# A change to a kernel

A Trainium2 kernel in raw Bass. Each change is traced through the code before it is run; then its result is given, and at the end why.

## The inputs

From the reference program:

~~~python
kernel_name = 'mk_perceiver_d2_seqx_r4_52f1ef'
~~~

The reference program's inputs, by name, type and shape:

~~~text
x: float32 [8, 64, 256]
ctx_1024: float32 [8, 1024, 256]
mask_BxSxS2_bk0: bool [8, 64, 1024]
L0_xattn_Wq: float32 [256, 256]
L0_xattn_Wkv: float32 [512, 256]
L0_xattn_Wo: float32 [256, 256]
L0_xattn_nbias: float32 [1]
L0_attn_W_B: float32 [256, 256]
L0_attn_b_B: float32 [256]
L0_attn_W_C: float32 [256, 256]
L0_attn_b_C: float32 [256]
L0_attn_W_dt1: float32 [256, 64]
L0_attn_b_dt1: float32 [64]
L0_attn_W_dt2: float32 [64, 256]
L0_attn_b_dt2: float32 [256]
L0_attn_omega_base: float32 [256]
L0_attn_D: float32 [256]
L0_attn_W_out: float32 [256, 256]
L0_attn_b_out: float32 [256]
L0_ffn_q_w: float32 [256, 256]
L0_ffn_q_b: float32 [256]
L0_ffn_k_w: float32 [256, 128]
L0_ffn_k_b: float32 [128]
L0_ffn_v_w: float32 [256, 128]
L0_ffn_v_b: float32 [128]
L0_ffn_o_w: float32 [256, 256]
L0_ffn_o_b: float32 [256]
L0_ffn_router_w: float32 [256, 8]
L0_ffn_router_b: float32 [8]
L0_ffn_w1: float32 [8, 256, 512]
L0_ffn_b1: float32 [8, 512]
L0_ffn_w2: float32 [8, 512, 256]
L0_ffn_b2: float32 [8, 256]
L1_xattn_w_q: float32 [256, 1024]
L1_xattn_w_k: float32 [256, 1024]
L1_xattn_w_v: float32 [256, 1024]
L1_xattn_w_o: float32 [1024, 256]
L1_attn_Wq: float32 [256, 512]
L1_attn_bq: float32 [512]
L1_attn_Wk: float32 [256, 512]
L1_attn_bk: float32 [512]
L1_attn_Wv: float32 [256, 512]
L1_attn_bv: float32 [512]
L1_attn_Wo: float32 [512, 256]
L1_attn_bo: float32 [256]
L1_attn_alpha: float32 [8, 64]
L1_attn_aug_param: float32 [1, 8, 64]
L1_attn_ln_scale: float32 [256]
L1_attn_ln_bias: float32 [256]
L1_ffn_Wg: float32 [256, 8]
L1_ffn_bg: float32 [8]
L1_ffn_W1: float32 [8, 256, 1024]
L1_ffn_b1: float32 [8, 1024]
L1_ffn_W2: float32 [8, 1024, 256]
L1_ffn_b2: float32 [8, 256]
~~~

## The kernel

This version passes the check below. Parts that the changes do not touch are left out, as marked.

~~~python
import concourse.bass as bass
from concourse import mybir
from contextlib import ExitStack
F32 = mybir.dt.float32
F32R = mybir.dt.float32r
BF16 = mybir.dt.bfloat16
U8 = mybir.dt.uint8
ALU = mybir.AluOpType
ACT = mybir.ActivationFunctionType
AX = mybir.AxisListType.X
P = 128
B, T, D = 8, 64, 256
NT = B * T
TT = NT // P
DC = D // P
S = 1024
KT = S // P
E = 8
LN_EPS = 1e-5
MAGIC = 12582912.0
def bc(ap, axis, n):
    v = ap.unsqueeze(axis)
    shape = list(v.shape)
    shape[axis] = n
    return v.broadcast_to(shape)
# ... lines 26 to 35 left out
    def step(ins, wait=True):
        count[0] += 1
        ins.then_inc(sem, 1)
        if wait:
            engine.wait_ge(sem, count[0])
    return step
class Core:
# ... lines 43 to 45 left out
        self.xn = self.sb("xn", [P, TT, D])
        self.xnT = self.sb("xnT", [P, DC, NT])
        self.ident = self.sb("ident", [P, P])
        self.stats = self.sb("stats", [P, TT, 6])
        self.meanvar = self.sb("meanvar", [P, TT, 2])
        self.vareps = self.sb("vareps", [P, TT])
        self.std = self.sb("std", [P, TT])
        self.rstd = self.sb("rstd", [P, TT])
        self.newton = self.sb("newton", [P, TT])
        self.psum = ctx.enter_context(nc.psum_tensor("ps", [P, 4096], F32))
        self.ps = [self.psum[:, 1024 * i:1024 * i + 1024] for i in range(4)]
    def sb(self, name, shape, dt=F32, ctx=None):
        return (ctx or self.ctx).enter_context(self.nc.sbuf_tensor(name, shape, dt))
    def sem(self, name):
        s = self.nc.alloc_semaphore(name=name)
        self.sems.append(s)
        return s
# ... lines 63 to 65 left out
    def warm(self, bank, count):
        for _ in range(count):
            self.nc.tensor.matmul(self.bank(bank)[:, 0:P], self.ident[:], self.ident[:], start=True, stop=True)
    def bank(self, i):
        return self.ps[i // 2][:, 512 * (i % 2):512 * (i % 2) + 512]
class Norm:
    def __init__(self, core, tag):
        self.c = core
        self.var = core.sem(tag + "_ln_var")
        self.std = core.sem(tag + "_ln_std")
        self.xn = core.sem(tag + "_xn_ready")
        self.xnT_psum = core.sem(tag + "_xnT_psum")
        self.xnT = core.sem(tag + "_xnT_ready")
    def vector_stats(self, step, src, first=0):
        c, nc = self.c, self.c.nc
        for j in range(first, TT):
            step(nc.vector.bn_stats(c.stats[:, j, :], src[:, j, :]), j == TT - 1)
        for j in range(TT):
            step(nc.vector.bn_aggr(c.meanvar[:, j, :], c.stats[:, j, :]), j == TT - 1)
    def vector_norm(self, eng, step, src, dst, eps, ready, first=0):
# ... lines 86 to 92 left out
    def vector_rstd(self, eng, step):
        c, nc = self.c, self.c.nc
        eng.wait_ge(self.std, 1)
        step(nc.vector.reciprocal(c.rstd[:], c.std[:]))
        step(nc.vector.tensor_tensor(c.newton[:], c.rstd[:], c.rstd[:], ALU.mult))
        step(nc.vector.scalar_tensor_tensor(c.newton[:], c.newton[:], -0.5, c.vareps[:], ALU.mult, ALU.mult))
        step(nc.vector.scalar_tensor_tensor(c.rstd[:], c.newton[:], 1.5, c.rstd[:], ALU.add, ALU.mult))
    def vector(self, eng, step, first=0):
        c, nc = self.c, self.c.nc
        self.vector_norm(eng, step, c.x, c.xn, LN_EPS, self.xn, first)
        self.vector_transposed(eng)
# ... lines 104 to 107 left out
    def scalar_std(self, eng):
        c, nc = self.c, self.c.nc
        eng.wait_ge(self.var, 1)
        nc.scalar.activation(c.std[:], c.vareps[:], ACT.Sqrt).then_inc(self.std, 1)
    def scalar(self, eng):
        c, nc = self.c, self.c.nc
        self.scalar_std(eng)
        self.scalar_transposed(eng)
# ... lines 116 to 121 left out
    def tensor(self, eng, warm=12, between=0):
        c, nc = self.c, self.c.nc
        c.warm(7, warm)
        self.tensor_turn(eng)
        c.warm(7, between)
        eng.wait_ge(self.xnT, DC)
# ... lines 128 to 135 left out
def product3(nc, out, a, b, start, stop, skip=False):
    for n, (i, j) in enumerate(((0, 0), (0, 1), (1, 0))):
        last = nc.tensor.matmul(out, a[i], b[j], start=start and n == 0, stop=stop and n == 2,
                                skip_group_check=skip)
    return last
def xattn0(core, x_d, ctxT_d, maskT_d, wqT_d, wkvT_d, woT_d, nbias_d):
    nc = core.nc
    H, HD = 16, 16
    HC = P // HD
    RT, HR = 4, 2
# ... lines 146 to 149 left out
    with ExitStack() as ctx:
        sb = lambda name, shape, dt=F32: core.sb("a_" + name, shape, dt, ctx)
        sem = lambda name: core.sem("a_" + name)
# ... lines 153 to 176 left out
        x_in, wk_in, wv_in, w_in, const = sem("x_in"), sem("wk_in"), sem("wv_in"), sem("w_in"), sem("const")
# ... lines 178 to 187 left out
        o_ready, y_psum, x_out = sem("o_ready"), sem("y_psum"), sem("x_out")
        split_count = lambda b, c: 2 * DC + DC * (b - 1) + c + 1
        norm = Norm(core, "a")
        ident, x = core.ident, core.x
# ... lines 192 to 244 left out
        def _(act):
# ... lines 246 to 255 left out
            def queries(b):
                if b >= 2:
                    act.wait_ge(s_psum, KT * (b - 1))
                for g in range(HR):
                    A.activation(qd[b % 2][:, :, g, :], qT[:, :, b * T:(b + 1) * T], ACT.Copy,
                                 scale=pairmask[:, g:g + 1]).then_inc(qd_ready, 1)
# ... lines 262 to 281 left out
            def squares(n):
# ... lines 283 to 285 left out
                A.activation(pr[:, n % NP, :], u[:, n % NU, :], ACT.Square, bias=nb[:],
                             scale=HD ** -0.5).then_inc(p_ready, 1)
# ... lines 288 to 337 left out
        def _(dve):
# ... lines 339 to 345 left out
            def remainder_weights(i):
                cols = slice(D * i, D * i + D)
# ... lines 348 to 544 left out
def memory0(core, a):
# ... lines 546 to 550 left out
    with ExitStack() as ctx:
        sb = lambda name, shape, dt=F32: core.sb("b_" + name, shape, dt, ctx)
        sem = lambda name: core.sem("b_" + name)
# ... lines 554 to 557 left out
        tri, share, quarter, dummy = sb("tri", [P, P]), sb("share", [P, P]), sb("quarter", [P, 1]), sb("dummy", [P, 1])
# ... lines 559 to 561 left out
        shift = sb("shift", [P, len(factors)])
# ... lines 563 to 571 left out
        const, rows_ready, pool_step, dve_step = sem("const"), sem("rows_ready"), sem("pool_step"), sem("dve_step")
# ... lines 573 to 579 left out
        y_psum, base_ready, x_out = sem("y_psum"), sem("base_ready"), sem("x_out")
        norm = Norm(core, "b")
        x, xn, xnT = core.x, core.xn, core.xnT
# ... lines 583 to 619 left out
        def _(act):
# ... lines 621 to 627 left out
            for h in range(HALVES):
# ... lines 629 to 633 left out
                for i in range(len(factors)):
                    A.activation(part(square[i], h), part(ez, h), ACT.Square, bias=shift[:, i:i + 1],
                                 scale=gain).then_inc(square_ready, 1)
# ... lines 637 to 702 left out
        def _(pe):
# ... lines 704 to 706 left out
            def bias(bank, i):
# ... lines 708 to 775 left out
class Gate:
    def __init__(self, core, ctx, tag, top, scale):
        self.c, self.top, self.scale, self.tag = core, top, scale, tag
        sb = lambda name, shape: core.sb(tag + name, shape, F32, ctx)
        self.rw, self.rb = sb("_gate_w", [P, DC, E]), sb("_gate_b", [P, E])
        self.tri = sb("_gate_tri", [P, E, E])
# ... lines 782 to 784 left out
        self.rank = sb("_gate_rank", [P, TT, E])
        self.wT = sb("_gate_wT", [E, NT])
        sem = lambda name: core.sem(tag + "_gate_" + name)
        self.inn, self.const = sem("in"), sem("const")
# ... lines 789 to 798 left out
    def vector(self, dve, step):
        V = self.c.nc.vector
        p, w = self.p, self.w
        dve.wait_ge(self.const, 1)
        dve.wait_ge(self.inn, 32)
        dve.wait_ge(self.logits, 1)
        lg = self.c.bank(7)[:, 0:TT * E].rearrange("p (j e) -> p j e", e=E)
        step(V.tensor_tensor(p[:], lg, bc(self.rb[:], 1, TT), ALU.add))
        step(V.reduce_max(self.mx[:], p[:], AX))
        V.tensor_tensor(p[:], p[:], bc(self.mx[:], 2, E), ALU.subtract).then_inc(self.shifted, 1)
        dve.wait_ge(self.exp, 1)
        step(V.reduce_sum(self.sm[:], p[:], AX))
        step(V.reciprocal(self.sm[:], self.sm[:]))
        step(V.tensor_tensor(p[:], p[:], bc(self.sm[:], 2, E), ALU.mult))
        mine, other = bc(p[:], 3, E), bc(p[:], 2, E)
        step(V.tensor_tensor(self.gt[:], other, mine, ALU.is_gt))
        step(V.tensor_tensor(self.eq[:], other, mine, ALU.is_equal))
        merged = lambda v: v[:].rearrange("p j e f -> p j (e f)")
        step(V.tensor_tensor(merged(self.eq), merged(self.eq),
                             bc(self.tri[:].rearrange("p e f -> p (e f)"), 1, TT), ALU.mult))
        step(V.tensor_tensor(self.gt[:], self.gt[:], self.eq[:], ALU.add))
        step(V.reduce_sum(self.rank[:], self.gt[:], AX))
        last = V.scalar_tensor_tensor(w[:], self.rank[:], float(self.top), p[:], ALU.is_lt, ALU.mult)
        if self.top > 1:
            step(last)
            step(V.reduce_sum(self.sm[:], w[:], AX))
            step(V.tensor_scalar(self.sm[:], self.sm[:], 1e-8, None, ALU.add))
            step(V.reciprocal(self.sm[:], self.sm[:]))
            step(V.tensor_scalar(self.sm[:], self.sm[:], self.scale, None, ALU.mult))
            last = V.tensor_tensor(w[:], w[:], bc(self.sm[:], 2, E), ALU.mult)
        last.then_inc(self.weights, 1)
        dve.wait_ge(self.weights, 1)
    def scalar(self, act):
        A = self.c.nc.scalar
        act.wait_ge(self.shifted, 1)
        A.activation(self.p[:], self.p[:], ACT.Exp).then_inc(self.exp, 1)
# ... lines 835 to 842 left out
class Experts:
# ... lines 844 to 848 left out
        sb = lambda name, shape, dt=F32: core.sb(tag + name, shape, dt, ctx)
# ... lines 850 to 859 left out
        sem = lambda name: core.sem(tag + "_" + name)
# ... lines 861 to 872 left out
    def load(self, sp, e, i, w1_d, w2_d):
        rows = self.HF * P
        one = slice(e, e + 1) if isinstance(e, int) else bass.ds(e, 1)
# ... lines 876 to 922 left out
    def scalar(self, act, inT):
        A, NF = self.c.nc.scalar, self.NF
        def body(e):
            for f in range(NF):
                n = NF * e + f
                act.wait_ge(self.h_psum, n + 1)
                self.wait_slot(act, self.h_lo, e, f, self.RH)
                bias = self.b1[:, e, f:f + 1] if isinstance(e, int) else self.b1[:, bass.ds(e, 1), f]
                A.activation(self.h[:, f % self.RH, :], self.c.bank(f % 4), self.func,
                             bias=bias).then_inc(self.h_ready, 1)
                act.wait_ge(self.h_ready, n + 1)
                self.wait_slot(act, self.y, e, f, self.RG)
                A.copy(self.hp[0][:, f % self.RG, :], self.h[:, f % self.RH, :]).then_inc(self.h_hi, 1)
                if f < 2 and (not isinstance(e, int) or e > 0):
                    self.high(act, e, (1, 3)[f])
                if f >= NF - 2 and (not isinstance(e, int) or e < E - 1):
                    self.high(act, e + 1, (0, 2)[f - NF + 2])
        act.wait_ge(self.in_ready, self.in_count)
        A.copy(self.inp[0][:], inT[:]).then_inc(self.in_hi, 1)
        self.gate.scalar(act)
        act.wait_ge(self.b_in, 32)
        each(act, E, body)
        act.wait_ge(self.gate.wT_psum, 1)
        A.copy(self.gate.wT[:], self.c.bank(0)[0:E, :]).then_inc(self.gate.wT_ready, 1)
    def vector(self, dve, step, inT):
        V, x = self.c.nc.vector, self.c.x
        def low(e, f):
            dve.wait_ge(self.h_hi, self.NF * e + f + 1)
            V.tensor_tensor(self.hp[1][:, f % self.RG, :], self.h[:, f % self.RH, :],
                            self.hp[0][:, f % self.RG, :].bitcast(F32), ALU.subtract).then_inc(self.h_lo, 1)
        def accumulate(e):
            dve.wait_ge(self.y, self.NF * e + self.NF)
            wait_if_positive(dve, self.y_read, TT * e)
            for j in range(TT):
                weight = self.gate.w[:, j, e:e + 1] if isinstance(e, int) else self.gate.w[:, j, bass.ds(e, 1)]
                V.scalar_tensor_tensor(x[:, j, :], self.c.bank(4 + j)[:, 0:D], weight, x[:, j, :], ALU.mult,
                                       ALU.add).then_inc(self.y_read, 1)
        def body(e):
            for f in range(self.NF):
                if f == 1 and (not isinstance(e, int) or e > 0):
                    accumulate(e - 1)
                low(e, f)
        dve.wait_ge(self.in_hi, 1)
        V.tensor_tensor(self.inp[1][:], inT[:], self.inp[0][:].bitcast(F32), ALU.subtract).then_inc(self.in_lo, 1)
        self.gate.vector(dve, step)
        each(dve, E, body)
        dve.wait_ge(self.y_read, TT * (E - 1))
        for i in range(2):
            dve.wait_ge(self.bias_psum, i + 1)
            V.tensor_tensor(x[:, 2 * i:2 * i + 2, :], x[:, 2 * i:2 * i + 2, :],
                            self.c.bank(1 + i).rearrange("p (j d) -> p j d", d=D), ALU.add
                            ).then_inc(self.bias_read, 1)
        dve.wait_ge(self.bias_read, 2)
        for j in range(TT + 1):
            if j < TT:
                dve.wait_ge(self.y_tile, j + 1)
                V.scalar_tensor_tensor(x[:, j, :], self.c.bank(4 + j)[:, 0:D], self.gate.w[:, j, E - 1:E], x[:, j, :],
                                       ALU.mult, ALU.add).then_inc(self.x_done, 1)
            if j >= 1:
                dve.wait_ge(self.x_done, j)
                V.bn_stats(self.c.stats[:, j - 1, :], x[:, j - 1, :]).then_inc(self.x_stats, 1)
        dve.wait_ge(self.x_stats, TT)
# ... lines 985 to 1037 left out
        self.rw, self.rb, self.w1, self.b1, self.w2, self.b2 = weights
# ... lines 1039 to 1076 left out
def ffn0(core, a):
    nc = core.nc
    finished = core.retire_sems()
    H, HD = 16, 8
    HP = H // 2
    ROWS = 32
    HR = ROWS // HD
    NR = P // ROWS
    with ExitStack() as ctx:
        sem = lambda name: core.sem("c_" + name)
        mlaT = core.sb("c_mlaT", [P, DC, NT], F32, ctx)
        mlaT_ready = sem("mlaT_ready")
        mixture = Mixture(core, ctx, "d", 2, 4 * P, ACT.Gelu, 0.3, mlaT_ready,
                          [a["L0_ffn_" + n] for n in ("router_w", "router_b", "w1", "b1", "w2", "b2")])
        norm = Norm(core, "c")
        x, xn, xnT = core.x, core.xn, core.xnT
        with ExitStack() as inner:
# ... lines 1094 to 1106 left out
            const, pool_step, dve_step = sem("const"), sem("pool_step"), sem("dve_step")
# ... lines 1108 to 1148 left out
            def _(act):
# ... lines 1150 to 1155 left out
                A.activation(kT[:], core.bank(2), ACT.Identity, bias=bk[:]).then_inc(k_ready, 1)
                act.wait_ge(q_in, 32)
                act.wait_ge(q_psum, 1)
                A.activation(qT[:], core.bank(3), ACT.Identity, bias=bq[:]).then_inc(q_ready, 1)
# ... lines 1160 to 1163 left out
                def turned(j):
                    for half in range(2):
# ... lines 1166 to 1168 left out
                        A.copy(pT[:, j % 2, 512 * half:512 * half + 512], core.bank(4 + half)).then_inc(pT_ready, 1)
                def attended(j):
                    act.wait_ge(oT_psum, j + 1)
                    A.activation(aoT[:, j * P:(j + 1) * P], core.bank(7)[:, j * P:(j + 1) * P], ACT.Identity,
                                 bias=bv[:]).then_inc(oT_ready, 1)
                def projected(half):
                    cols = slice(NT // 2 * half, NT // 2 * half + NT // 2)
# ... lines 1176 to 1180 left out
                def values(b):
                    act.wait_ge(v_psum, b + 1)
                    for g in range(2):
                        half = slice(T * g, T * g + T)
                        A.copy(vd[half, 4 * b:4 * b + 4, :, g, 0:HD], vp(b)[half, :, :, g, :]).then_inc(vd_ready, 1)
# ... lines 1186 to 1230 left out
            def _(pe):
# ... lines 1232 to 1243 left out
                def scores(j):
# ... lines 1245 to 1247 left out
                    for second, tiles in enumerate((((0, 0), (0, 2), (1, 1), (1, 3)), ((0, 1), (0, 3), (1, 0), (1, 2)))):
                        if second == 1:
                            pe.wait_ge(s_first, NR * (j + 1))
                        for g, r in tiles:
                            b, rows = 2 * j + g, slice(ROWS * r, ROWS * r + ROWS)
                            cols = slice(HR * T * r, HR * T * r + HR * T)
# ... lines 1254 to 1281 left out
                def turn(j):
# ... lines 1283 to 1285 left out
                    t.transpose(core.bank(7)[:, j * P:(j + 1) * P], ao[:, j, :, :].rearrange("p h d -> p (h d)"),
                                core.ident[:]).then_inc(oT_psum, 1)
                def output(half):
                    pe.wait_ge(s_shifted, TT - 1)
                    pe.wait_ge(oT_ready, 2 * half + 2)
                    cols = slice(NT // 2 * half, NT // 2 * half + NT // 2)
# ... lines 1292 to 1323 left out
def xattn1(core, a, finished, early):
    nc = core.nc
    H, HD = 16, 64
    HP = H // 2
    NG = HP // 2
    x, xn, xnT = core.x, core.xn, core.xnT
    with ExitStack() as ctx:
        qc = core.sb("e_qc", [P, DC, B, H * T], F32, ctx)
        both = core.sb("e_raw", [P, DC * S + KT * D], F32, ctx)
# ... lines 1333 to 1337 left out
        HALF = HP // 2
        QD = 32
        KM = S // P
        qb = [core.sb("e_qb_" + n, [P, DC, H * T], F32R, ctx) for n in ("hi", "lo")]
        pr = [xn[:].rearrange("p j d -> p (j d)"), xnT[:].rearrange("p c n -> p (c n)")]
        negmax, total = core.sb("e_negmax", [P, HP], F32, ctx), core.sb("e_total", [P, HP], F32, ctx)
# ... lines 1344 to 1346 left out
        norm = Norm(core, "e")
# ... lines 1348 to 1355 left out
        def act_queries(b, half):
            cols = slice(HALF * P * half, HALF * P * (half + 1))
            nc.scalar.copy(qb[0][:, :, cols], queries_of(b, half)).then_inc(qb_hi, 1)
        def dve_queries(dve, b, half):
            cols = slice(HALF * P * half, HALF * P * (half + 1))
            dve.wait_ge(qb_hi, 2 * b + half + 3)
            nc.vector.tensor_tensor(qb[1][:, :, cols], queries_of(b, half), qb[0][:, :, cols].bitcast(F32),
                                    ALU.subtract).then_inc(qb_lo, 1)
        def pool_features(pool, b):
            hi, lo = cT[b % 2]
            for i in range(4):
                c, cols = i // 2, slice(S // 2 * (i % 2), S // 2 * (i % 2 + 1))
                pool.wait_ge(t_hi, 2 * b + c + 1)
                nc.gpsimd.tensor_tensor(lo[:, c, cols], rawT[:, c, cols], hi[:, c, cols].bitcast(F32),
                                        ALU.subtract).then_inc(t_lo, 1)
        def act_exponentials(act, b, p):
            act.wait_ge(max_ready, HP * b + p + 1)
            nc.scalar.activation(pr[p % NPR], core.ps[p % 2][:], ACT.Exp, bias=negmax[:, p:p + 1],
                                 accum_out=total[:, p:p + 1]).then_inc(exp_ready, 1)
# ... lines 1375 to 1378 left out
        def dve_divide(dve, b, p):
            n = HP * b + p
            dve.wait_ge(exp_ready, n + 1)
            nc.vector.reciprocal(total[:, p:p + 1], total[:, p:p + 1]).then_inc(recip, 1)
            dve.wait_ge(recip, n + 1)
            nc.vector.tensor_scalar(pr[p % NPR], pr[p % NPR], total[:, p:p + 1], None, ALU.mult).then_inc(p_ready, 1)
# ... lines 1385 to 1401 left out
        with ExitStack() as inner:
# ... lines 1403 to 1429 left out
            y_psum, x_out, x_stats = sem("y_psum"), sem("x_out"), sem("x_stats")
# ... lines 1431 to 1491 left out
            def _(pool):
                nc.clear_and_free_semaphores(finished)
                for i in range(4):
                    pool.wait_ge(wk_hi, i + 1)
                    ps = slice(2 * i, 2 * i + 2)
                    nc.gpsimd.tensor_tensor(wk2[1][:, ps, :], wk[:, ps, :], wk2[0][:, ps, :].bitcast(F32),
                                            ALU.subtract).then_inc(wk_lo, 1)
                pool_features(pool, 0)
                early.gpsimd()
                def keys(b, c):
                    for i in range(2):
                        ks, cols = slice(KM // 2 * i, KM // 2 * (i + 1)), slice(c * P, c * P + P)
                        pool.wait_ge(n_hi, 2 * b + c + 1)
                        nc.gpsimd.tensor_tensor(cN[1][:, ks, cols], raw[:, ks, cols], cN[0][:, ks, cols].bitcast(F32),
                                                ALU.subtract).then_inc(n_lo, 1)
# ... lines 1507 to 1515 left out
                nc.gpsimd.tensor_tensor(wo2[1], wo, wo2[0].bitcast(F32), ALU.subtract).then_inc(wo_lo, 1)
            @block.scalar
            def _(act):
                def features(b, c):
# ... lines 1520 to 1522 left out
                    nc.scalar.copy(cT[b % 2][0][:, c, :], rawT[:, c, :]).then_inc(t_hi, 1)
                def keys(b, c):
# ... lines 1525 to 1527 left out
                    cols = slice(c * P, c * P + P)
                    nc.scalar.copy(cN[0][:, :, cols], raw[:, :, cols]).then_inc(n_hi, 1)
# ... lines 1530 to 1533 left out
                def high(n):
                    act.wait_ge(pT_in[n % 2], 64 * (n // 2 + 1))
                    nc.scalar.copy(moved(pT_hi, n), moved(pT_lo, n).bitcast(F32)).then_inc(hi_ready, 1)
# ... lines 1537 to 1544 left out
                def attended(p):
                    act.wait_ge(v_psum, p + 1)
                    nc.scalar.copy(o2[0][:, p % 4, :], core.bank(p % 4)).then_inc(oT_act, 1)
                def query(p):
                    act.wait_ge(q_psum, p + 1)
                    nc.scalar.copy(q2[0][p // 4][:, p % 4, :], core.bank(2 + p % 2)).then_inc(q_hi, 1)
                def weights(i):
                    act.wait_ge(wk_in, 16)
                    ps = slice(2 * i, 2 * i + 2)
                    nc.scalar.copy(wk2[0][:, ps, :], wk[:, ps, :]).then_inc(wk_hi, 1)
# ... lines 1555 to 1558 left out
                def first_queries(i):
                    act.wait_ge(c_act, 4 * i + 4)
                    act.wait_ge(c_dve, 4 * i + 4)
                    nc.scalar.copy(qb[0][:, :, quarter(i)], qc[:, :, 0, quarter(i)]).then_inc(qb_hi, 1)
# ... lines 1563 to 1617 left out
                nc.scalar.copy(wo2[0], wo).then_inc(wo_hi, 1)
# ... lines 1619 to 1629 left out
            def _(dve):
# ... lines 1631 to 1636 left out
                def low(n):
                    dve.wait_ge(hi_ready, n + 1)
                    nc.vector.tensor_tensor(moved(pT_lo, n), moved(pT_lo, n).bitcast(F32), moved(pT_hi, n).bitcast(F32),
                                            ALU.subtract).then_inc(lo_dve, 1)
# ... lines 1641 to 1644 left out
                def query(p):
                    dve.wait_ge(q_hi, p + 1)
                    nc.vector.tensor_tensor(q2[1][p // 4][:, p % 4, :], core.bank(2 + p % 2),
                                            q2[0][p // 4][:, p % 4, :].bitcast(F32), ALU.subtract).then_inc(q_lo, 1)
# ... lines 1649 to 1652 left out
                def first_queries(i):
                    dve.wait_ge(qb_hi, i + 1)
                    nc.vector.tensor_tensor(qb[1][:, :, quarter(i)], qc[:, :, 0, quarter(i)],
                                            qb[0][:, :, quarter(i)].bitcast(F32), ALU.subtract).then_inc(qb_lo, 1)
# ... lines 1657 to 1707 left out
                for j in range(TT + 1):
                    if j < TT:
                        dve.wait_ge(y_psum, j + 1)
                        nc.vector.tensor_tensor(x[:, j, :], x[:, j, :], core.bank(4 + j)[:, 0:D], ALU.add
                                                ).then_inc(x_out, 1)
                    if j >= 1:
                        dve.wait_ge(x_out, j)
# ... lines 1715 to 1717 left out
            def _(pe):
# ... lines 1719 to 1742 left out
                def project(p, j):
                    cols = slice(j * P, j * P + P)
# ... lines 1745 to 1832 left out
def attn1(core, a, mixture, finished):
    nc = core.nc
    H, HD = 8, 64
# ... lines 1836 to 1838 left out
    x, xn, xnT = core.x, core.xn, core.xnT
    with ExitStack() as ctx:
        sb = lambda name, shape, dt=F32: core.sb("h_" + name, shape, dt, ctx)
        sem = lambda name: core.sem("h_" + name)
# ... lines 1843 to 1856 left out
        w_in, const, pool_step, dve_step = sem("w_in"), sem("const"), sem("pool_step"), sem("dve_step")
# ... lines 1858 to 1866 left out
        y_psum, x_out, rest_ready, x_stats = sem("y_psum"), sem("x_out"), sem("rest_ready"), sem("x_stats")
        last_ready = sem("last_ready")
        norm, norm2 = Norm(core, "h"), Norm(core, "i")
# ... lines 1870 to 1886 left out
        def _(pool):
# ... lines 1888 to 1909 left out
            pool.wait_ge(norm.xn, TT)
            g.tensor_tensor(x[:], x[:], bc(lnb[:], 1, TT), ALU.add).then_inc(x_biased, 1)
# ... lines 1912 to 1917 left out
        def _(act):
# ... lines 1919 to 1922 left out
            for c in range(HC):
                act.wait_ge(q_psum, c + 1)
                A.activation(q[:, c, :], core.bank(2 + c % 2), ACT.Identity, bias=bq[:, c:c + 1]).then_inc(q_ready, 1)
            for c in range(HC):
                act.wait_ge(q_ready, c + 1)
                A.activation(sig[:, c, :], q[:, c, :], ACT.Sigmoid, scale=aug[:, c:c + 1]).then_inc(sig_ready, 1)
            act.wait_ge(shifted, 1)
            A.activation(at[:], at[:], ACT.Exp, scale=HD ** -0.5).then_inc(exp_ready, 1)
            for c in range(HC):
                act.wait_ge(v_psum, c + 1)
                A.activation(v[:, c, :], core.bank(6 + c % 2), ACT.Identity, bias=bv[:, c:c + 1]).then_inc(v_ready, 1)
                if c == 0:
                    act.wait_ge(atT_psum, 1)
                    A.copy(atT[:], core.bank(1)[0:H, :]).then_inc(atT_ready, 1)
            norm2.scalar_std(act)
        @block.vector
        def _(dve):
# ... lines 1940 to 1951 left out
            lg = core.bank(0)[:, 0:TT * H].rearrange("p (j h) -> p j h", h=H)
            step(V.reduce_max(mx[:], lg, AX))
            V.tensor_tensor(at[:], lg, bc(mx[:], 2, H), ALU.subtract).then_inc(shifted, 1)
# ... lines 1955 to 1957 left out
            V.tensor_tensor(at[:], at[:], bc(sm[:], 2, H), ALU.mult).then_inc(at_ready, 1)
# ... lines 1959 to 1973 left out
            for j in range(TT):
                step(V.bn_aggr(core.meanvar[:, j, :], core.stats[:, j, :]), j == TT - 1)
            V.tensor_scalar(core.vareps[:], core.meanvar[:, :, 1], EPS, None, ALU.add).then_inc(norm2.var, 1)
            for j in range(TT):
                step(V.scalar_tensor_tensor(y[:, j, :], Y(j), core.meanvar[:, j, 0:1], lns[:], ALU.subtract, ALU.mult),
                     False)
            norm2.vector_rstd(dve, step)
            dve.wait_ge(x_biased, 1)
            for j in range(TT + 1):
                if j < TT:
                    V.scalar_tensor_tensor(x[:, j, :], y[:, j, :], core.rstd[:, j:j + 1], x[:, j, :], ALU.mult, ALU.add
                                           ).then_inc(x_out, 1)
                if j >= 1:
                    dve.wait_ge(x_out, j)
# ... lines 1988 to 1990 left out
        def _(pe):
            t = nc.tensor
            norm.tensor(pe, 10)
            def project(w, first_bank, done, read, start, end):
                for c in range(start, end):
                    if c >= 2:
                        pe.wait_ge(read, c - 1)
                    for i in range(DC):
                        last = t.matmul(core.bank(first_bank + c % 2), w[:, i, c * P:(c + 1) * P], xnT[:, i, :],
# ... lines 2000 to 2005 left out
            def sums(c):
                pe.wait_ge(prod_ready, c + 1)
                for j in range(TT):
                    last = t.matmul(core.bank(0)[:, j * H:(j + 1) * H], prod[:, c, j * P:(j + 1) * P], sel[:, c, :],
                                    start=c == j == 0, stop=c == HC - 1, skip_group_check=True)
# ... lines 2011 to 2022 left out
            for j in range(TT):
                last = t.transpose(core.bank(1)[0:H, j * P:(j + 1) * P], at[:, j, :], core.ident[:])
# ... lines 2025 to 2035 left out
            for j in range(TT):
                t.matmul(Y(j), share[:], bo[:], start=True, stop=False, skip_group_check=True)
            for c in range(HC):
                if c < HC - 1:
                    pe.wait_ge(o_ready, c + 1)
                else:
                    pe.wait_ge(last_ready, 1)
                for j in range(TT):
                    last = t.matmul(Y(j), prod[:, c, j * P:(j + 1) * P], wo[:, c, :], start=False, stop=c == HC - 1,
# ... lines 2045 to 2051 stand in the diff
    def __init__(self, core, tag, w1_d):
        self.c, self.w1_d = core, w1_d
        self.w1 = core.sb(tag + "_w1_0", [P, DC, 8 * P])
        self.zero = core.sb(tag + "_zero", [P, D])
        self.y_rows = core.nc.dram_tensor(tag + "_y_rows", (self.SLOTS, D), F32).ap()
        self.x_rows = core.nc.dram_tensor(tag + "_x_rows", (self.SLOTS, D), F32).ap()
        sem = lambda name: core.sem(tag + "_" + name)
# ... lines 2059 to 2061 left out
    def sync(self, sp):
# ... lines 2063 to 2065 left out
        sp.dma_start(self.y_rows[first:, :].rearrange("(i p) d -> p i d", p=P),
                     bc(self.zero[:], 1, self.DIRECT)).then_inc(self.zero_out, 16)
        sp.dma_start(self.x_rows[4 * P:, :].rearrange("(i p) d -> p i d", p=P),
                     bc(self.zero[:], 1, self.SLOTS // P - 4)).then_inc(self.zero_out, 16)
    ZEROS = 32
class Routed:
# ... lines 2072 to 2074 left out
    def __init__(self, core, ctx, tag, weights, norm, out_d, early):
        self.c, self.tag, self.norm, self.out_d, self.early = core, tag, norm, out_d, early
# ... lines 2077 to 2083 left out
        sb = lambda name, shape, dt=F32: core.sb(tag + name, shape, dt, ctx)
# ... lines 2085 to 2087 left out
        self.rw, self.rb = sb("_gate_w", [P, DC, E]), sb("_gate_b", [P, E])
# ... lines 2089 to 2092 left out
        self.tri, self.one = sb("_tri", [P, P], BF16), sb("_one", [P, P], BF16)
        self.eye, self.ones = sb("_eye", [P, P], BF16), sb("_ones", [P, P])
        sem = lambda name: core.sem(tag + "_" + name)
        self.gate_in, self.b_in, self.const = sem("gate_in"), sem("b_in"), sem("const")
# ... lines 2097 to 2100 left out
    def load_w1(self, sp, k, e):
        one = slice(e, e + 1) if isinstance(e, int) else bass.ds(e, 1)
        i = k % self.RING
        sp.dma_start(self.w1[i][:], self.w1_d[one, :, :].rearrange("o (c p) f -> (o p) c f", p=P)
                     ).then_inc(self.w1_in[i], 16)
    def load_w2(self, sp, k, e):
        one = slice(e, e + 1) if isinstance(e, int) else bass.ds(e, 1)
        i = k % self.RING
        sp.dma_start(self.w2[i][:], self.w2_d[one, :, :].rearrange("o (f p) d -> (o p) f d", p=P)
                     ).then_inc(self.w2_in[i], 16)
    def load_b1(self, sp, k, e):
        one = slice(e, e + 1) if isinstance(e, int) else bass.ds(e, 1)
        p, first = k // 2, self.BS * (k % 2)
        i = p % (self.RING // 2)
        if k == self.NB - 1:
            for half in range(2):
                cols = slice(self.F // 2 * half, self.F // 2 * (half + 1))
                sp.dma_start(self.b1[i][self.BS * half:self.BS * (half + 1), 0:self.F // 2],
                             self.b1_d[one, cols].rearrange("o f -> (o f)").partition_broadcast(self.BS)
# ... lines 2120 to 2126 left out
    def prepare_sync(self, sp):
        sp.dma_start(self.rw[:], self.rw_d.rearrange("(c p) e -> p c e", p=P)).then_inc(self.gate_in, 16)
        sp.dma_start(self.rb[:], self.rb_d.partition_broadcast(P)).then_inc(self.gate_in, 16)
# ... lines 2130 to 2135 left out
    CONSTANTS = 10
    def prepare_gpsimd(self, pool):
        g = self.c.nc.gpsimd
        step = stepper(pool, self.pool_step)
# ... lines 2140 to 2146 left out
        g.memset(self.one[:], 1.0).then_inc(self.const, 1)
        g.memset(self.ones[:], 1.0).then_inc(self.const, 1)
        step(g.memset(self.tri[:], 1.0))
        g.affine_select(out=self.tri[:], in_=self.tri[:], compare_op=ALU.is_gt, fill=0.0, base=0,
# ... lines 2151 to 2154 left out
        last = self.NP - 1
        pool.wait_ge(self.const, self.CONSTANTS - 1)
        g.iota(self.rows[self.BS:P, last:last + 1], [[0, 1]], base=P * last, channel_multiplier=1,
               **exact).then_inc(self.const, 1)
    def run(self):
        core, nc, norm, tag = self.c, self.c.nc, self.norm, self.tag
        x, xn, xnT = core.x, core.xn, core.xnT
# ... lines 2162 to 2166 left out
        with ExitStack() as ctx:
# ... lines 2168 to 2174 left out
            xs = [sb("_x_" + n, [P, TT, D], F32R) for n in ("hi", "lo")]
            lg, ex = sb("_lg", [P, TT, E]), sb("_ex", [P, TT, E])
            mx, sm, top = sb("_mx", [P, TT]), sb("_sm", [P, TT]), sb("_top", [P, TT])
            cand, best = sb("_cand", [P, TT, E]), sb("_best", [P, TT])
            mine = sb("_mine", [P, TT, E], BF16)
# ... lines 2180 to 2182 left out
            over, place = sb("_over", [P, TT, E]), sb("_place", [P, TT])
# ... lines 2184 to 2192 left out
            y = [[sb(f"_y{i}_{n}", [P, D], F32R) for n in ("hi", "lo")] for i in range(2)]
            whole = [xnT[:, i, 0:D] for i in range(2)]
            back, place32 = xn, sb("_place32", [P, TT], mybir.dt.uint32)
            early, VIA = self.early, NP - self.early.DIRECT
            place_ready, y_out, y_back = sem("place_ready"), [sem("y_out_even"), sem("y_out_odd")], [sem(f"y_back_{i}") for i in range(2)]
# ... lines 2198 to 2203 stand in the diff
            expert_ready, diag_ready = sem("expert_ready"), sem("diag_ready")
            row_psum, row_ready = sem("row_psum"), sem("row_ready")
            perm_ready, permT_ready = sem("perm_ready"), sem("permT_ready")
            g_psum, xg_ready, h_psum, h_biased = sem("g_psum"), sem("xg_ready"), sem("h_psum"), sem("h_biased")
# ... lines 2208 to 2214 stand in the diff
            block = ctx.enter_context(nc.Block())
            @block.sync
            def _(sp):
                def reload(p, experts):
                    sp.wait_ge(h_psum, 2 * (p - RP + 1))
# ... lines 2220 to 2239 left out
                for i in range(2):
                    sp.wait_ge(x_out, 2 * i + 2)
                    sp.dma_start(rows[:, 2 * i:2 * i + 2, :], x[:, 2 * i:2 * i + 2, :]).then_inc(stored, 16)
                sp.wait_ge(stored, 32)
            @block.gpsimd
# ... lines 2245 to 2250 stand in the diff
                for j in range(TT):
                    g.indirect_dma_start(early.x_rows, rows(j), xn[:, j, :], None).then_inc(x_put, 16)
                pool.wait_ge(x_put, 16 * TT)
                pool.wait_ge(g_psum, 1)
                for i in range(2):
# ... lines 2256 to 2260 left out
                for i in range(2):
                    pool.wait_ge(y_out[i], 16 * VIA // 2)
                pool.wait_ge(xs_lo, 1)
                for j in range(TT):
                    g.indirect_dma_start(back[:, j, :], None, early.y_rows, rows(j)).then_inc(y_back[j // 2], 16)
# ... lines 2266 to 2272 stand in the diff
                A.activation(ex[:], lg[:], ACT.Exp).then_inc(exped, 1)
                act.wait_ge(mineT_psum, 1)
                A.copy(mineT[:], y_bank[0:E, :]).then_inc(mineT_ready, 1)
                act.wait_ge(row_psum, 1)
                A.copy(slotrow[:], route_bank).then_inc(row_ready, 1)
                def turned(n):
# ... lines 2279 to 2281 left out
                    A.copy(hT[n % 2][:], hT_bank(n).rearrange("p (f n) -> p f n", f=4)).then_inc(hT_ready, 1)
                def high(p):
                    act.wait_ge(y_psum, min(2 * p + 2, NCH))
                    if p < VIA:
                        if p >= 2:
                            act.wait_ge(y_out[p % 2], 16 * (p // 2))
                        A.copy(whole[p % 2], y_bank[:, 0:D]).then_inc(y_hi, 1)
# ... lines 2289 to 2291 left out
                    A.copy(y[p % 2][0][:], y_bank[:, 0:D]).then_inc(y_hi, 1)
# ... lines 2293 to 2297 left out
                        high(p - 1)
                    for n in steps(p):
                        turned(n)
                high(NP - 1)
            @block.vector
# ... lines 2303 to 2316 stand in the diff
                step(V.scalar_tensor_tensor(cand[:], lg[:], 0.0, bc(self.order[:], 1, TT), ALU.is_ge, ALU.mult))
# ... lines 2318 to 2330 stand in the diff
                step(V.tensor_tensor(over[:], over[:], mine[:], ALU.mult))
                step(V.reduce_sum(place[:], over[:], AX))
                step(V.tensor_scalar(best[:], best[:], float(BS), float(E * BS), ALU.mult, ALU.add))
                step(V.tensor_tensor(slot[:], best[:], place[:], ALU.add))
                def gathered(g):
                    dve.wait_ge(g_psum, g + 1)
                    if g >= 2:
                        dve.wait_ge(h_psum, 4 * (g - 1))
                    V.tensor_copy(xg[g % 2][:], gather_bank.rearrange("p (c n) -> p c n", c=DC)).then_inc(xg_ready, 1)
# ... lines 2340 to 2349 left out
                for j in range(TT):
                    V.tensor_scalar(diag[:, j, :], core.ident[:], slot[:, j:j + 1], None,
                                    ALU.mult).then_inc(diag_ready, 1)
                V.tensor_copy(place32[:], slot[:]).then_inc(place_ready, 1)
                step(V.tensor_tensor(before[:], bc(last_x[:], 1, EXTRA), bc(self.index[:], 2, E), ALU.is_le))
# ... lines 2355 to 2375 left out
                def low(p):
                    dve.wait_ge(y_hi, p + 1)
                    V.tensor_tensor(y[p % 2][1][:], y_bank[:, 0:D], y[p % 2][0][:].bitcast(F32), ALU.subtract
# ... lines 2379 to 2391 left out
                                           ALU.add).then_inc(x_via, 1)
                dve.wait_ge(x_via, TT)
                dve.wait_ge(placed, NP - VIA)
                for j in range(TT):
                    V.scalar_tensor_tensor(x[:, j, :], acc(j), top[:, j:j + 1], x[:, j, :], ALU.mult,
                                           ALU.add).then_inc(x_out, 1)
# ... lines 2398 to 2424 stand in the diff
                        pe.wait_ge(xg_ready, g)
                    for c in range(DC):
                        for j in range(TT):
                            for i in range(2):
                                last = t.matmul(gather_bank[:, 2 * P * c:2 * P * c + 2 * P],
                                                xs[i][:, j, c * P:(c + 1) * P], perm[g][:, j, :],
                                                start=j == 0 and i == 0, stop=j == TT - 1 and i == 1)
                    last.then_inc(g_psum, 1)
                def gather_rows(g):
                    pe.wait_ge(x_in[g - 2], 16)
                    pe.wait_ge(xg_ready, g)
                    for c in range(DC):
                        for i in range(2):
                            last = t.transpose(gather_bank[:, 2 * P * c + P * i:2 * P * c + P * i + P],
                                               xr[g - 2][:, i, c * P:(c + 1) * P], core.ident[:])
# ... lines 2440 to 2456 left out
                def turn(n):
# ... lines 2458 to 2462 left out
                    for f in range(4):
                        last = t.transpose(hT_bank(n)[:, P * f:P * f + P], h[n % 2][:, f * P:(f + 1) * P], core.ident[:])
                    last.then_inc(hT_psum, 1)
                def output(n):
# ... lines 2467 to 2475 left out
                    for f in range(4):
                        for side in range(2):
                            k, part = (2 * p, side) if alone(p) else (2 * p + side, i)
                            at = BS * side
                            last = t.matmul(y_bank[at:at + BS, 0:D], hT[n % 2][:, f, at:at + BS],
# ... lines 2481 to 2483 left out
                def scatter(k):
                    pe.wait_ge(permT_ready, k - VIA + 1)
                    pe.wait_ge(y_lo, k - VIA + 1)
                    for j in range(TT):
                        for i in range(2):
                            last = t.matmul(acc(j), permT[k % 2][:, j * P:(j + 1) * P], y[k % 2][i][:],
                                            start=k == VIA and i == 0 and j % 2 == 0, stop=k == NP - 1 and i == 1,
                                            skip_group_check=True)
                    last.then_inc(placed, 1)
                pe.wait_ge(xs_lo, 1)
# ... lines 2494 to 2516 left out
                for j in range(TT):
                    t.matmul(acc(j), mineT[:, j * P:(j + 1) * P], self.b2[:], start=False, stop=False,
                             skip_group_check=True)
                scatter(NP - 1)
def attn1_ffn1(core, a, out, early, finished):
    with ExitStack() as ctx:
        norm = Norm(core, "j")
        mixture = Routed(core, ctx, "k", [a["L1_ffn_" + n] for n in ("Wg", "bg", "W1", "b1", "W2", "b2")], norm, out,
# ... lines 2525 to 2529 left out
        core = Core(nc, ctx)
# ... lines 2531 to 2569 left out
~~~

## The check

Each version is built for the chip and then run in the instruction-level simulator with its race detector on. The run must end, and the outputs must be finite and agree with the reference within bounds. A version can fail by a data race, a semaphore race, a deadlock, NaN or inf, wrong values, a read of memory that it has not written, or a refusal by the build. The simulator fills memory that was never written with NaN and refuses most reads of bytes that still belong to an earlier tile. The race detector takes semaphore waits and drains, with what follows from them, as order. Queue order serves between TensorE's matmuls and transposes, except in the row-tile case below; on another engine it does not order a compute instruction's write after an earlier compute instruction's read, whatever the distance. It also counts as data races, when nothing orders them, two engines on one PSUM bank and 32-partition quadrant, reads included; two matmuls from different row tiles of one tiling mode into one bank and quadrant; and two Pool instructions in which different Q7 cores both read or both write the same 16 partitions, the cores being counted from each operand's start partition. A wait on an engine's compute instruction covers its earlier compute instructions. Most reads of SBUF or PSUM bytes last written under another tensor's name are refused, padding included.

## Change 1, to the kernel above

~~~diff
--- before.py
+++ after.py
@@ -2045,7 +2045,12 @@
                                     skip_group_check=True)
                     if c == HC - 1:
                         last.then_inc(y_psum, 1)
-            core.warm(2, 19)
+            core.warm(2, 18)
+            for j in range(TT):
+                pe.wait_ge(x_out, j + 1)
+                for k in range(DC):
+                    last = t.transpose(core.bank(4 + k)[:, j * P:(j + 1) * P], x[:, j, k * P:(k + 1) * P], core.ident[:])
+                last.then_inc(mixture.norm.xnT_psum, 1)
 class Ahead:
     SLOTS = 8 * P
     DIRECT = 2
@@ -2198,6 +2203,8 @@
             xr = [xnT[:, :, D:NT], sb("_xr", [P, 2, D])[:]]
             x_put, x_in = sem("x_put"), [sem(f"x_in_{i}") for i in range(2)]
             dve_step = sem("dve_step")
+            shift = sb("_shift", [P, TT])
+            shift_ready, colsum, totals = sem("shift_ready"), sem("colsum"), sem("totals")
             xs_hi, xs_lo = sem("xs_hi"), sem("xs_lo")
             logits, shifted, exped, mine_ready = sem("logits"), sem("shifted"), sem("exped"), sem("mine_ready")
             counts, mineT_psum, mineT_ready = sem("counts"), sem("mineT_psum"), sem("mineT_ready")
@@ -2208,7 +2215,7 @@
             h_ready, hT_psum, hT_ready, y_psum = sem("h_ready"), sem("hT_psum"), sem("hT_ready"), sem("y_psum")
             y_hi, y_lo, placed = sem("y_hi"), sem("y_lo"), sem("placed")
             x_out, stored, x_via = sem("x_out"), sem("stored"), sem("x_via")
-            gather_bank, y_bank, route_bank = core.bank(0), core.bank(1), core.bank(7)
+            gather_bank, y_bank, route_bank, sums_bank = core.bank(0), core.bank(1), core.bank(7), core.bank(3)
             h_bank = lambda n: core.bank(2 + n % 2)
             hT_bank = lambda n: core.bank(4 if n % 2 == 0 else 7)
             acc = lambda j: core.bank(5 + j // 2)[:, D * (j % 2):D * (j % 2) + D]
@@ -2245,6 +2252,8 @@
             def _(pool):
                 g = nc.gpsimd
                 rows = lambda j: bass.IndirectOffsetOnAxis(ap=place32[:, j:j + 1], axis=0)
+                pool.wait_ge(xs_hi, 1)
+                g.tensor_tensor(xs[1][:], xn[:], xs[0][:].bitcast(F32), ALU.subtract).then_inc(xs_lo, 1)
                 pool.wait_ge(place_ready, 1)
                 pool.wait_ge(early.zero_out, early.ZEROS)
                 pool.wait_ge(norm.xn, TT)
@@ -2266,7 +2275,14 @@
             @block.scalar
             def _(act):
                 A = nc.scalar
-                norm.scalar(act)
+                act.wait_ge(norm.xnT_psum, TT)
+                A.copy(xnT[:, 0, :], core.bank(4)).then_inc(norm.xnT, 1)
+                norm.scalar_std(act)
+                A.copy(xnT[:, 1, :], core.bank(5)).then_inc(norm.xnT, 1)
+                act.wait_ge(shift_ready, 1)
+                for j in range(TT):
+                    A.activation(xn[:, j, :], x[:, j, :], ACT.Identity, bias=shift[:, j:j + 1],
+                                 scale=core.rstd[:, j:j + 1]).then_inc(norm.xn, 1)
                 act.wait_ge(norm.xn, TT)
                 A.copy(xs[0][:], xn[:]).then_inc(xs_hi, 1)
                 act.wait_ge(shifted, 1)
@@ -2303,14 +2319,20 @@
             def _(dve):
                 V = nc.vector
                 step = stepper(dve, dve_step)
-                norm.vector(dve, step, TT)
-                dve.wait_ge(xs_hi, 1)
-                V.tensor_tensor(xs[1][:], xn[:], xs[0][:].bitcast(F32), ALU.subtract).then_inc(xs_lo, 1)
+                by_expert = lambda cols: route_bank[:, cols].rearrange("p (j e) -> p j e", e=E)
+                norm.vector_stats(step, x, TT)
+                mean = core.meanvar[:, :, 0]
+                V.tensor_scalar(core.vareps[:], core.meanvar[:, :, 1], LN_EPS, None, ALU.add).then_inc(norm.var, 1)
+                dve.wait_ge(colsum, 1)
+                step(V.tensor_tensor(over[:], bc(sums_bank[:, 0:E], 1, TT), bc(mean, 2, E), ALU.mult))
+                norm.vector_rstd(dve, step)
+                V.scalar_tensor_tensor(shift[:], mean, -1.0, core.rstd[:], ALU.mult, ALU.mult).then_inc(shift_ready, 1)
                 dve.wait_ge(self.const, self.CONSTANTS)
                 dve.wait_ge(self.gate_in, 32)
                 dve.wait_ge(logits, 1)
-                by_expert = lambda cols: route_bank[:, cols].rearrange("p (j e) -> p j e", e=E)
-                step(V.tensor_tensor(lg[:], by_expert(slice(0, TT * E)), bc(self.rb[:], 1, TT), ALU.add))
+                step(V.tensor_tensor(lg[:], by_expert(slice(0, TT * E)), over[:], ALU.subtract))
+                step(V.tensor_tensor(lg[:], lg[:], bc(core.rstd[:], 2, E), ALU.mult))
+                step(V.tensor_tensor(lg[:], lg[:], bc(self.rb[:], 1, TT), ALU.add))
                 step(V.reduce_max(mx[:], lg[:], AX))
                 V.tensor_tensor(lg[:], lg[:], bc(mx[:], 2, E), ALU.subtract).then_inc(shifted, 1)
                 dve.wait_ge(shifted, 1)
@@ -2318,13 +2340,14 @@
                 step(V.tensor_reduce(best[:], cand[:], AX, ALU.min))
                 V.tensor_tensor(mine[:], bc(self.order[:], 1, TT), bc(best[:], 2, E),
                                 ALU.is_equal).then_inc(mine_ready, 1)
-                dve.wait_ge(counts, 1)
-                rank, total = by_expert(slice(32, 64)), route_bank[:, 64:64 + E]
+                dve.wait_ge(totals, 1)
+                rank, total = by_expert(slice(32, 64)), sums_bank[:, E:2 * E]
                 step(V.tensor_tensor(more[:], bc(total, 2, EXTRA), bc(self.steps[:], 1, E), ALU.is_gt))
                 step(V.reduce_sum(extra[:], more[:], AX))
                 step(V.tensor_tensor_scan(last_x[:], self.ones[:, 0:E], extra[:], 0.0, ALU.mult, ALU.add))
                 step(V.tensor_tensor(first_x[:], last_x[:], extra[:], ALU.subtract))
                 step(V.scalar_tensor_tensor(jump[:], first_x[:], float(BS), self.first[:], ALU.mult, ALU.add))
+                dve.wait_ge(counts, 1)
                 step(V.scalar_tensor_tensor(over[:], rank, float(BS), bc(jump[:], 1, TT), ALU.is_ge, ALU.mult))
                 step(V.tensor_tensor(over[:], over[:], rank, ALU.add))
                 dve.wait_ge(mine_ready, 1)
@@ -2398,27 +2421,35 @@
             @block.tensor
             def _(pe):
                 t = nc.tensor
-                norm.tensor(pe, 8)
                 pe.wait_ge(self.gate_in, 32)
-                for j in range(TT):
-                    for c in range(DC):
+                pe.wait_ge(self.const, self.CONSTANTS)
+                for c in range(DC):
+                    last = t.matmul(sums_bank[:, 0:E], self.ones[:], self.rw[:, c, :], start=c == 0,
+                                    stop=c == DC - 1)
+                last.then_inc(colsum, 1)
+                core.warm(2, 2)
+                for c in range(DC):
+                    pe.wait_ge(norm.xnT, c + 1)
+                    for j in range(TT):
                         last = t.matmul(route_bank[:, j * E:(j + 1) * E], xnT[:, c, j * P:(j + 1) * P],
-                                        self.rw[:, c, :], start=c == 0, stop=c == DC - 1)
+                                        self.rw[:, c, :], start=c == j == 0, stop=c == DC - 1, skip_group_check=True)
                 last.then_inc(logits, 1)
-                pe.wait_ge(self.const, self.CONSTANTS)
+                core.warm(2, 6)
                 pe.wait_ge(mine_ready, 1)
+                for i in range(TT):
+                    last = t.matmul(sums_bank[:, E:2 * E], self.one[:], mine[:, i, :], start=i == 0,
+                                    stop=i == TT - 1)
+                last.then_inc(totals, 1)
                 for j in range(TT):
                     for i in range(j + 1):
-                        t.matmul(route_bank[:, 32 + j * E:32 + (j + 1) * E], self.tri[:] if i == j else self.one[:],
+                        last = t.matmul(route_bank[:, 32 + j * E:32 + (j + 1) * E], self.tri[:] if i == j else self.one[:],
                                  mine[:, i, :], start=i == 0, stop=i == j)
-                for i in range(TT):
-                    last = t.matmul(route_bank[:, 64:64 + E], self.one[:], mine[:, i, :], start=i == 0,
-                                    stop=i == TT - 1)
-                last.then_inc(counts, 1)
+                        if i == j == TT - 1:
+                            last.then_inc(counts, 1)
                 for j in range(TT):
                     last = t.matmul(y_bank[0:E, j * P:(j + 1) * P], mine[:, j, :], self.eye[:], start=True, stop=True)
                 last.then_inc(mineT_psum, 1)
-                core.warm(2, 9)
+                core.warm(2, 14)
                 def gather(g):
                     pe.wait_ge(perm_ready, TT * (g + 1))
                     if g >= 1:
~~~

### Trace

1. The hunks in diff order.
 - attn1 PE: `core.warm(2, 18)`, then eight transposes of `x` into banks 4 and 5, with four increments on `mixture.norm.xnT_psum`.
 - Routed names: `shift` [P, 4] and the semaphores `shift_ready`, `colsum`, `totals`; `sums_bank` is bank 3.
 - Pool: now forms `xs[1]`.
 - ACT: copies banks 4 and 5 to `xnT`, takes the std and writes `xn` from `x`.
 - DVE: drops `norm.vector` and the `xs[1]` subtraction, corrects the logits with `over`, reads totals from bank 3.
 - PE: drops `norm.tensor`, adds column sums in bank 3, loops logits c-outer, puts totals first, changes warm counts.

2. attn1 transposes. At j=0, `pe.wait_ge(x_out, 1)` precedes reads of `x[:, 0, 0:128]` and `x[:, 0, 128:256]`, written to columns 0:128 of banks 4 and 5. At j=3 the wait is 4 and the columns are 384:512. Could DVE still be writing those bytes? `x_out` rides on the `scalar_tensor_tensor` that writes `x[:, j, :]`. Later ones write other j, and `x_biased` is waited for before the loop. Closed.

3. Could banks 4 and 5 still have readers in attn1? The map of `Y(j)` is left out. If Y lies there, DVE reads it in `y[:, j, :], Y(j), ...`, issued before the stepped rstd chain and the `x_out` increments. A wait on `x_out` covers those earlier DVE instructions. ACT's printed reads are banks 2, 3, 6, 7 and 1. PE's own earlier writes are in queue order. Each transpose overwrites and never needs an accumulated bit. Closed by `pe.wait_ge(x_out, j + 1)`.

4. Is `xnT_psum` the same semaphore on both sides? `Norm(core, "j")` is built and handed to `Routed`, which keeps it as `self.norm`; attn1 receives `mixture`. Four increments meet `act.wait_ge(norm.xnT_psum, TT)` with TT=4. The old increments were inside `norm.tensor`, now removed, so no second source remains. Whether a left-out line clears it between blocks cannot be seen; the pool's clear takes `finished`, a set passed in from outside.

5. ACT evacuation. `xnT[:, 0, :]` takes bank 4, [128, 512]; then `scalar_std` waits for `norm.var`; then bank 5. Does a cycle form? DVE raises `norm.var` after four `bn_aggr` and a `tensor_scalar`, none waiting on PE or ACT. DVE then waits for `colsum`, which PE raises after `gate_in` and `const` only. PE waits for `norm.xnT` 1, then 2, both from ACT copies. No cycle. The DVE share of `xnT` increments left with `norm.vector`, so the two increments come from one in-order engine.

6. DVE statistics. `vector_stats(step, x, TT)` runs no `bn_stats`; the stats come from attn1's closing loop as before. The last `bn_aggr` is waited for, so `meanvar` is complete when `vareps` is formed. `vector_rstd` waits for `std`, which follows ACT's wait on `var`; `vareps` is therefore ordered before the Newton step. Each of its four operations steps with a wait, so `shift = mean * -1 * rstd` reads settled values.

7. `over` early: `bc(sums_bank[:, 0:E], 1, TT)` and `bc(mean, 2, E)` are both [128, 4, 8]. That is one PSUM tensor and one SBUF tensor, which the Trainium skill's PSUM page allows (at most one tensor input from PSUM). Are the bytes written? PE writes 8 columns on all 128 partitions, since `self.ones` is [P, P]; the sum runs over 128 rows for c=0 (start) and c=1 (stop). Every partition gets the column sum of `rw`. Closed by `dve.wait_ge(colsum, 1)`.

8. Logits in bank 7. Trips: (c=0, j=0) starts; (0,1), (0,2), (0,3) have start=False; then (1,0) to (1,3). Does j=1 add to stale data? The Trainium skill's PSUM page says `first_mm` clears the bits of the whole bank in the written quadrants and a later matmul overwrites where the bit is clear. Columns 8:16, 16:24 and 24:32 are disjoint, so c=0 overwrites and c=1 adds. `skip_group_check=True` is passed. Values are right.

9. Algebra: `xnT` now holds raw x, so `lg = rstd * (x·rw − mean·colsum) + rb`, equal to the normalised product plus `rb`. The products are fp32, so only rounding differs; an almost tied expert choice is a small exposure. Each `lg` operation is stepped, and `over` is not rewritten until after the subtraction has been waited for.

10. `xn`: ACT computes `rstd * x + shift` for j=0..3, behind `shift_ready`. The `bias` and `scale` are [P, 1] SBUF operands, legal there. `act.wait_ge(norm.xn, TT)` precedes the copy to `xs[0]`. Does DVE later overwrite `x` while ACT reads? The final additions follow `y_back` data, which Pool issues after `norm.xn` reached 4. Ordered.

11. Pool subtraction: all operands in SBUF, so the PSUM ban on GpSimd is not touched. It waits for `xs_hi`, hence for `xn`. PE reads `xs` after `pe.wait_ge(xs_lo, 1)`, covering both halves. The indirect gather overwrites `back = xn`; is the subtraction's read done? `pool.wait_ge(xs_lo, 1)` stands just before it, and `x_put` is waited for as well. The source partitions match core for core. Closed.

12. Bank 3 is also `h_bank` for odd n. Could an h matmul meet DVE's read of `total`? `more` reads it behind `totals`; any h needs `xg_ready`, raised by a later DVE instruction. PE's totals write follows `mine_ready`, after DVE's read of columns 0:8. While DVE reads bank 3, PE works in banks 7, 1 and 2. No shared access.

13. Bank 7 ranks. `mine_ready` follows DVE's reading of logits. DVE does not touch bank 7 until `dve.wait_ge(counts, 1)`, placed directly before the first `rank` operand. `counts` rides on the matmul i=j=3, the last rank write. The `total` name is used only in `more`, on SBUF thereafter. Columns 64:72 are no longer read for `total`.

14. Reuse of `xnT` as `whole` and `xr`: `whole` is written after `y_psum`, long after the logits matmuls. Bank 4 (`hT`) and bank 5 (`acc`) are rewritten only after PE passed `norm.xnT` 2, so ACT's reads are over. Space grows by 16 bytes a partition and three semaphores; the left-out totals cannot be formed.

15. Weighing: no race, cycle or unwritten read was found. The riskiest new access is PE writing banks 4 and 5 across the block edge, closed by `pe.wait_ge(x_out, j + 1)` on one side and `act.wait_ge(norm.xnT_psum, TT)` on the other. The remaining doubt lies in unseen semaphore totals and left-out bank maps. The forecast is a pass.

Verdict before the run: it passes the check (chance of passing: 84 in 100).

### Result

The version passed the check. It also gave the right result on a Trainium2 chip.

## Why change 1 passed

A near version failed with a data race:

~~~text
PsumBankConflict: PSUM bank conflict (core 0): DVE READ(ps) and the earlier PE WRITE(ps) both use PSUM bank 7, partitions 0-31, and nothing orders them: the earlier instruction is PE instruction #5731 and engine DVE is only synchronized with PE instructions through #5725.
Prior Instruction I-11010 :  PE Matmult out=[dt.float32@ps_set+3608:[[4096, 128], [1, 8]]] in=[dt.float32@k_gate_w_set:[[16, 128], [1, 8]], dt.float32@xnT_set+384:[[1024, 128], [1, 128]]] start_tensor_calc=False stop_tensor_calc=False tile_size=(128, 128) tile_position=(0, 0) 
[cut]
~~~

From that version to this one (the hunks that bear on the fault; 2 others are left out):

~~~diff
--- before.py
+++ after.py
@@ -2216,5 +2216,5 @@
             y_hi, y_lo, placed = sem("y_hi"), sem("y_lo"), sem("placed")
             x_out, stored, x_via = sem("x_out"), sem("stored"), sem("x_via")
-            gather_bank, y_bank, route_bank = core.bank(0), core.bank(1), core.bank(7)
+            gather_bank, y_bank, route_bank, sums_bank = core.bank(0), core.bank(1), core.bank(7), core.bank(3)
             h_bank = lambda n: core.bank(2 + n % 2)
             hT_bank = lambda n: core.bank(4 if n % 2 == 0 else 7)
@@ -2325,5 +2325,5 @@
                 V.tensor_scalar(core.vareps[:], core.meanvar[:, :, 1], LN_EPS, None, ALU.add).then_inc(norm.var, 1)
                 dve.wait_ge(colsum, 1)
-                step(V.tensor_tensor(over[:], bc(route_bank[:, 72:72 + E], 1, TT), bc(mean, 2, E), ALU.mult))
+                step(V.tensor_tensor(over[:], bc(sums_bank[:, 0:E], 1, TT), bc(mean, 2, E), ALU.mult))
                 norm.vector_rstd(dve, step)
                 V.scalar_tensor_tensor(shift[:], mean, -1.0, core.rstd[:], ALU.mult, ALU.mult).then_inc(shift_ready, 1)
@@ -2425,5 +2425,5 @@
                 pe.wait_ge(self.const, self.CONSTANTS)
                 for c in range(DC):
-                    last = t.matmul(route_bank[:, 72:72 + E], self.ones[:], self.rw[:, c, :], start=c == 0,
+                    last = t.matmul(sums_bank[:, 0:E], self.ones[:], self.rw[:, c, :], start=c == 0,
                                     stop=c == DC - 1)
                 last.then_inc(colsum, 1)
~~~

The weakest place is DVE's read of the column sums while PE goes on working. PE raises `colsum` and then, with no wait on DVE, issues `core.warm(2, 2)` and the logits matmuls into `route_bank`, which is bank 7. DVE waits only for `colsum`, so nothing orders its read against those matmuls. What keeps it right is `sums_bank` = `core.bank(3)`: the read `bc(sums_bank[:, 0:E], 1, TT)` is in a bank that PE leaves alone then.

The near version read `route_bank[:, 72:72 + E]`. Its message names a PE write at ps+3608; 3608 − 3584 = 24, so columns 24 to 31 of bank 7. With `xnT_set+384` that is the logits matmul c=0, j=3. The DVE read is likely the `over` product: two warm matmuls and four logits matmuls after #5725 give #5731.

Disjoint columns do not help. The check's rule, and the PSUM page's for the chip, goes by bank and quadrant, reads included. The near version's `total` lines are not printed; read from bank 7 behind `totals`, `total` would have the same shape against the rank matmuls, and `sums_bank[:, E:2 * E]` rules that out here.

The trace in hindsight. The forecast was right. Step 12 decided it: "While DVE reads bank 3, PE works in banks 7, 1 and 2", which is the separation the near version lacked. Recounted: eight transposes and four increments, 16 bytes a partition, three semaphores, eight logits trips. Step 15 ranked banks 4 and 5 as riskiest; the near run points at the column-sum read instead.

Steps resting on left-out lines: 3 (the map of `Y(j)`), 4 and 5 (other increments inside the norm helpers), 6 (the closing `bn_stats` loop), 10 (the wait on `y_back`) and 12 (the h matmuls' waits). The pass settles these for the checker; the correct chip run shows the values right there.

To carry over. When a result is handed to another engine early while TensorE keeps writing, check that the reader's bank differs from every bank TensorE writes before the next wait on that reader; disjoint columns of one bank are not enough.
